# A change to a kernel

A Trainium2 kernel in raw Bass for eight cores. Each change is traced through the code before it is run; then its result is given, and at the end why.

## The inputs

From the reference program:

~~~python
kernel_name = 'mk_recurrent_d1_jaxref_1024_42d1f3'
def setup_inputs(seed: int = 0):
    np.random.seed(seed)
    _w = jnp.asarray
    def _L0_attn_setup():
        import jax, jax.numpy as jnp
        import numpy as np
        B, S, D, H = (4, 4096, 1024, 16)
        HD = D // H
        LN_EPS = 1e-05
        def _layernorm(y, gamma, beta):
            mu = jnp.mean(y, axis=-1, keepdims=True)
            var = jnp.mean(jnp.square(y - mu), axis=-1, keepdims=True)
            return (y - mu) * jax.lax.rsqrt(var + LN_EPS) * gamma + beta
        key = jax.random.key(seed)
        ks = jax.random.split(key, 6)
        s = 1.0 / np.sqrt(D)
        x = jax.random.normal(ks[0], (B, S, D), dtype=jnp.float32)
        decay = jnp.full((H,), 0.999, dtype=jnp.float32)
        Wq = jax.random.normal(ks[1], (D, D), dtype=jnp.float32) * s
        Wv = jax.random.normal(ks[2], (D, D), dtype=jnp.float32) * s
        Wo = jax.random.normal(ks[3], (D, D), dtype=jnp.float32) * s
        Wg = jax.random.normal(ks[4], (D, D), dtype=jnp.float32) * s
        ln_gamma = jnp.ones((D,), dtype=jnp.float32)
        ln_beta = jnp.zeros((D,), dtype=jnp.float32)
        return {'x': x, 'decay': decay, 'Wq': Wq, 'Wv': Wv, 'Wo': Wo, 'Wg': Wg, 'ln_gamma': ln_gamma, 'ln_beta': ln_beta}
    _L0_attn_in = _L0_attn_setup()
    def _L0_ffn_setup():
        import jax, jax.numpy as jnp
        import numpy as np
        D_IN, D_H, D_OUT = (1024, 1024, 1024)
        D_MOE = 4096
        N_EXPERTS = 8
        TOP_K = 2
        key = jax.random.key(seed)
        ks = jax.random.split(key, 10)
        s = lambda d: 1.0 / np.sqrt(d)
        x = jax.random.normal(ks[0], (2, 2048, D_IN), dtype=jnp.float32)
        W_in = jax.random.normal(ks[1], (D_IN, D_H), dtype=jnp.float32) * s(D_IN)
        b_in = jnp.zeros((D_H,), jnp.float32)
        W_gate = jax.random.normal(ks[2], (D_H, N_EXPERTS), dtype=jnp.float32) * s(D_H)
        b_gate = jnp.zeros((N_EXPERTS,), jnp.float32)
        W1 = jax.random.normal(ks[3], (N_EXPERTS, D_H, D_MOE), dtype=jnp.float32) * s(D_H)
        b1 = jnp.zeros((N_EXPERTS, D_MOE), jnp.float32)
        W2 = jax.random.normal(ks[4], (N_EXPERTS, D_MOE, D_H), dtype=jnp.float32) * s(D_MOE)
        b2 = jnp.zeros((N_EXPERTS, D_H), jnp.float32)
        W_out = jax.random.normal(ks[5], (D_H, D_OUT), dtype=jnp.float32) * s(D_H)
        b_out = jnp.zeros((D_OUT,), jnp.float32)
        return {'x': x, 'W_in': W_in, 'b_in': b_in, 'W_gate': W_gate, 'b_gate': b_gate, 'W1': W1, 'b1': b1, 'W2': W2, 'b2': b2, 'W_out': W_out, 'b_out': b_out}
    _L0_ffn_in = _L0_ffn_setup()
    _d = {
        "L0_attn_x": _L0_attn_in["x"],
        "L0_attn_decay": _L0_attn_in["decay"],
        "L0_attn_Wq": _L0_attn_in["Wq"],
        "L0_attn_Wv": _L0_attn_in["Wv"],
        "L0_attn_Wo": _L0_attn_in["Wo"],
        "L0_attn_Wg": _L0_attn_in["Wg"],
        "L0_attn_ln_gamma": _L0_attn_in["ln_gamma"],
        "L0_attn_ln_beta": _L0_attn_in["ln_beta"],
        "L0_ffn_W_in": _L0_ffn_in["W_in"],
        "L0_ffn_b_in": _L0_ffn_in["b_in"],
        "L0_ffn_W_gate": _L0_ffn_in["W_gate"],
        "L0_ffn_b_gate": _L0_ffn_in["b_gate"],
        "L0_ffn_W1": _L0_ffn_in["W1"],
        "L0_ffn_b1": _L0_ffn_in["b1"],
        "L0_ffn_W2": _L0_ffn_in["W2"],
        "L0_ffn_b2": _L0_ffn_in["b2"],
        "L0_ffn_W_out": _L0_ffn_in["W_out"],
        "L0_ffn_b_out": _L0_ffn_in["b_out"],
    }
    _x0 = _d["L0_attn_x"]
    _d["L0_attn_x"] = jax.random.normal(jax.random.fold_in(jax.random.key(seed), 1), (2, 8192, 1024), dtype=_x0.dtype)
    del _x0
    return _d
~~~

## The kernel

This version passes the check below. Parts that the changes do not touch are left out, as marked.

~~~python
import contextlib
import numpy as np
import ml_dtypes
from concourse import bacc
import concourse.bass as bass
import concourse.mybir as mybir
from concourse.bass_utils import run_bass_kernel_spmd
F32 = mybir.dt.float32
BF16 = mybir.dt.bfloat16
I32 = mybir.dt.int32
AF = mybir.ActivationFunctionType
ALU = mybir.AluOpType
AX = mybir.AxisListType
NCORES = 8
D = 1024
H = 16
HD = 64
DM = 4096
NE = 8
T = 2048
NT = T // 128
PRE = 6144
NPRE = PRE // 128
NJ = NT + NPRE
LN_EPS = 1e-5
NX = 8
NR = 33
NP1 = NT - NT // 4
CAP = 512
NS = (2 * T + NE * (CAP - 1)) // CAP
NB = NS * 4
ND = 3 + NPRE
OUT = 1.0e6
CONST_VALS = [0.0, 1.0, LN_EPS, -0.5, -1.0]
CK = {}
# ... lines 36 to 40 left out
NCK = sum(w for _, w in CK.values())
CT = {}
# ... lines 43 to 45 left out
NCT = sum(w for _, w in CT.values())
NCB = 4 * 128
PRE_BESIDE = {t: c for c, t in enumerate(t for t in range(NT) if t % 4)}
JOBS = [(True, 0), (True, 1)]
# ... lines 50 to 53 left out
        JOBS.append((False, PRE_BESIDE[_t]))
JOBS += [(False, c) for c in range(NP1, NPRE)]
OWN_JOB = {n: j for j, (own, n) in enumerate(JOBS) if own}
PRE_JOB = {n: j for j, (own, n) in enumerate(JOBS) if not own}
def prefix_upto(tau):
    return NP1 + -(-(NPRE - NP1) * (tau + 1) // NT)
WQ_AFTER, WG_AFTER, WO_AFTER = 18, 26, 34
def scale_group(j):
    return (0, 0) if j == 0 else ((j - 1) // 2 * 2 + 1, min((j - 1) // 2 * 2 + 2, NJ - 1))
def build_nc():
    nc = bacc.Bacc("TRN2", target_bir_lowering=False)
    def din(name, shape, dtype=F32):
        return nc.dram_tensor(name, list(shape), dtype, kind="ExternalInput").ap()
# ... lines 67 to 71 left out
    w_qd = din("w_qd", (128, 8 * D))
    w_vd = din("w_vd", (128, 8 * D))
    w_gd = din("w_gd", (128, 8 * D))
# ... lines 75 to 84 left out
    y_out = nc.dram_tensor("y_out", [T, D], F32, kind="ExternalOutput").ap()
    h_scr = nc.dram_tensor("h_scr", [T, D], BF16, kind="Internal").ap()
    s_scr = nc.dram_tensor("s_scr", [T, D], BF16, kind="Internal").ap()
    y_scr = nc.dram_tensor("y_scr", [NS * CAP, D], BF16, kind="Internal").ap()
    BASE = 16896
    def sb(name, shape, dtype, at):
        return nc.alloc_sbuf_tensor_at(name, list(shape), dtype, offset=BASE + at).ap()
    H1, H2, MID, LOW = 0, 65536, 131072, 163840
# ... lines 93 to 95 left out
    wv_t = sb("wv_t", (128, 8, D), BF16, H1 + 32768)
    win_t = sb("win_t", (128, 8, D), BF16, H1 + 49152)
    wo_t = sb("wo_t", (128, 8, D), BF16, H1 + 49152)
    wq_t = sb("wq_t", (128, 8, D), BF16, MID)
    wg_t = sb("wg_t", (128, 8, D), BF16, MID + 16384)
    xnT = sb("xnT", (128, NT, D), BF16, H2)
    v_all = sb("v_all", (128, NT, D), BF16, H2 + 32768)
    xst = [sb("xst%d" % i, (128, D), F32, H1 + 4096 * i) for i in range(NX)]
    xno = sb("xno", (128, D), BF16, LOW)
    xnp = [sb("xnp%d" % i, (128, D), BF16, LOW + 2048 + 2048 * i) for i in range(4)]
    hb = [sb("hb%d" % i, (128, D), BF16, LOW + 10240 + 2048 * i) for i in range(2)]
    hTb = sb("hTb", (128, D), BF16, LOW + 14336)
    b_in = sb("b_in", (128, D), F32, LOW + 26624)
    e_hi = sb("e_hi", (128, 256), BF16, LOW + 24576)
    e_lo = sb("e_lo", (128, 256), BF16, LOW + 25088)
    zd = sb("zd", (128, ND, 2 * H), BF16, LOW + 34816)
    ltab = sb("ltab", (128, H, 128), BF16, LOW + 38080)
# ... lines 113 to 122 left out
    def tcol(n, rows=128):
        return temp[0:rows, CT[n][0]:CT[n][0] + CT[n][1]]
    zexp, tdiff, tri, tpow = tcol("zexp"), tcol("tdiff"), tcol("tri"), tcol("tpow")
    eexp, emask = tcol("eexp"), tcol("emask")
    a_fm = sb("a_fm", (128, 8, 32), BF16, LOW + 10240)
    c0hi = sb("c0hi", (32, D), BF16, LOW + 6144)
    c0 = sb("c0", (32, D), BF16, LOW + 8192)
    cmask = sb("cmask", (128, D), F32, H1 + 16384)
    chi = sb("chi", (128, D), BF16, H1 + 20480)
    cgrp = [sb("cgrp%d" % g, (128, D), BF16, LOW + 18432 + 2048 * g) for g in range(2)]
    yb = sb("yb", (128, D), F32, LOW)
    y2 = sb("y2", (128, D), BF16, LOW + 4096)
    y2T = sb("y2T", (128, D), BF16, LOW + 6144)
    qb = [sb("qb%d" % i, (128, D), BF16, LOW + 8192 + 2048 * i) for i in range(2)]
# ... lines 137 to 141 left out
    def small(name, shape, dtype, until):
        n = int(np.prod(shape[1:])) * mybir.dt.size(dtype)
        a = sb(name, shape, dtype, off[0])
        off[0] = (off[0] + n + 31) & ~31
        assert off[0] <= until, name
        return a
    def rtab(name, shape, dtype=F32):
        return small(name, shape, dtype, H1 + 32768)
# ... lines 150 to 164 left out
    def rres(name, shape, dtype=F32):
        return small(name, shape, dtype, LOW + 44224)
# ... lines 167 to 194 left out
    def kept(name, shape, dtype):
        return small(name, shape, dtype, 212480)
# ... lines 197 to 208 left out
    def kcol(n):
        return keep[:, CK[n][0]:CK[n][0] + CK[n][1]]
# ... lines 211 to 217 left out
    ps_all = nc.alloc_psum_tensor("ps_all", [128, 4096], F32).ap()
    ps_bf = ps_all.bitcast(BF16)
    def bank(b, n=1):
        return ps_all[:, b * 512:(b + n) * 512]
    def bank_bf(b):
        return ps_bf[:, b * 1024:(b + 1) * 1024]
# ... lines 224 to 239 left out
    with stack:
        def sem(name):
            return stack.enter_context(nc.semaphore(name))
        s_keep, s_temp, s_bin, s_bf = sem("s_keep"), sem("s_temp"), sem("s_bin"), sem("s_bf")
        s_x = [sem("s_x%d" % i) for i in range(NX)]
        s_win = [sem("s_win%d" % i) for i in range(2)]
        s_wq, s_wv, s_wg, s_wo = [sem(n) for n in ("s_wq", "s_wv", "s_wg", "s_wo")]
        s_wgate, s_gb = sem("s_wgate"), sem("s_gb")
        s_hst = [sem("s_hst%d" % i) for i in range(2)]
        s_w1 = [sem("s_w1_%d" % i) for i in range(8)]
        s_w2 = [sem("s_w2_%d" % i) for i in range(8)]
        s_sst = sem("s_sst")
        s_hg, s_yst = sem("s_hg"), sem("s_yst")
        s_wout, s_bout = sem("s_wout"), sem("s_bout")
        s_xe = [sem("s_xe%d" % i) for i in range(4)]
# ... lines 255 to 258 left out
        p_xt, p_pre, p_prod, p_ht, p_lg = [sem(n) for n in ("p_xt", "p_pre", "p_prod", "p_ht", "p_lg")]
# ... lines 260 to 262 left out
        a_log, a_zd, a_lx, a_pv, a_phi, a_ev, a_ehi = [sem(n) for n in (
            "a_log", "a_zd", "a_lx", "a_pv", "a_phi", "a_ev", "a_ehi")]
        a_xt, a_q, a_ht, a_v, a_g = [sem(n) for n in ("a_xt", "a_q", "a_ht", "a_v", "a_g")]
# ... lines 266 to 269 left out
        v_dec, v_zero, v_zarg, v_lt, v_plo, v_pz, v_em, v_elo = [sem(n) for n in (
            "v_dec", "v_zero", "v_zarg", "v_lt", "v_plo", "v_pz", "v_em", "v_elo")]
        v_bs, v_ag, v_h = [sem(n) for n in ("v_bs", "v_ag", "v_h")]
# ... lines 273 to 279 left out
        blk = stack.enter_context(nc.Block())
        def job_rows(j):
            own, n = JOBS[j]
            return (x_own if own else x_pre)[n * 128:(n + 1) * 128, :]
        GROUP_AT = {4 * g - 3: g for g in range(1, 4)}
        order = [("i", tau) for tau in range(NT)] + [("v", tau) for tau in range(NT)]
        order += [("c", 0), ("q", 0), ("g", 0)]
        for tau in range(NT):
            if tau + 1 < NT:
                order.append(("q", tau + 1))
            if tau > 0:
                order.append(("o", tau - 1))
            if tau + 1 < NT:
# ... lines 293 to 298 left out
        def sync_program(e):
            e.dma_start(out=xst[0], in_=job_rows(0)).then_inc(s_x[0], 16)
            e.dma_start(out=bft, in_=bf_d).then_inc(s_bf, 16)
            for j in range(1, 3):
                e.dma_start(out=xst[j], in_=job_rows(j)).then_inc(s_x[j], 16)
            e.wait_ge(s_win[0], 16)
            e.dma_start(out=xst[3], in_=job_rows(3)).then_inc(s_x[3], 16)
            e.dma_start(out=b_in, in_=b_in_d).then_inc(s_bin, 16)
            for j in range(4, NX):
                e.dma_start(out=xst[j], in_=job_rows(j)).then_inc(s_x[j], 16)
            for j in range(NX, NJ):
                own, n = JOBS[j - NX]
                e.wait_ge(a_xo if own else a_xp, n + 1)
                e.dma_start(out=xst[j % NX], in_=job_rows(j)).then_inc(s_x[j % NX], 16)
            e.wait_ge(v_h, NT)
            e.dma_start(out=gamma_f, in_=gamma_d).then_inc(s_gb, 16)
            e.dma_start(out=beta_f, in_=beta_d).then_inc(s_gb, 16)
# ... lines 316 to 346 left out
        def gpsimd_program(e):
# ... lines 348 to 354 left out
            def row_scale(r, n, agg, count):
                m = done[0]
                h = 2 * (m % 2)
                e.wait_ge(agg, count)
                if m >= 2:
                    e.wait_ge(q_rs, m - 1)
                e.tensor_scalar(veps[:, h:h + n], mv[:, r:r + n, 1], LN_EPS, None, ALU.add).then_inc(q_eps, 1)
                e.wait_ge(q_eps, m + 1)
                e.tensor_tensor(rstd[:, r:r + n], veps[:, h:h + n],
                                neghalf.to_broadcast([128, n]), ALU.pow).then_inc(q_rs, 1)
                done[0] += 1
            def row_shift(r, n):
                e.wait_ge(q_rs, done[0])
                e.tensor_tensor(nmr[:, r:r + n], mv[:, r:r + n, 0], rstd[:, r:r + n], ALU.mult).then_inc(q_mu, 1)
                done[1] += 1
                e.wait_ge(q_mu, done[1])
                e.tensor_scalar(nmr[:, r:r + n], nmr[:, r:r + n], -1.0, None, ALU.mult).then_inc(q_nm, 1)
            j = 0
            while j < NJ:
                j0, j1 = scale_group(j)
                row_scale(j0 % NR, j1 - j0 + 1, v_ag, j1 + 1)
                row_shift(j0 % NR, j1 - j0 + 1)
                if j1 == 0:
                    e.dma_start(out=wv_t, in_=w_vd).then_inc(s_wv, 16)
                if j1 == WQ_AFTER:
                    e.wait_ge(v_lt, 1)
                    e.wait_ge(a_zd, 1)
                    e.dma_start(out=wq_t, in_=w_qd).then_inc(s_wq, 16)
                if j1 == WG_AFTER:
                    e.wait_ge(v_pz, 8)
                    e.wait_ge(v_elo, 1)
                    e.dma_start(out=wg_t, in_=w_gd).then_inc(s_wg, 16)
                if j1 == WO_AFTER:
                    e.wait_ge(p_prod, prod_no["i", NT - 1] + 1)
                    e.dma_start(out=wo_t, in_=w_od).then_inc(s_wo, 16)
                j = j1 + 1
            def first_w1(p):
                e.dma_start(out=w1h[:, p], in_=w1d[p * 128:p * 128 + 128, :]).then_inc(s_w1[p], 16)
            def first_w2(d):
                e.dma_start(out=w2h[:, d], in_=w2d[d * 128:d * 128 + 128, :]).then_inc(s_w2[d], 16)
            def gather(i):
                dst = hg0 if i == 0 else hg
                for tb in range(4):
                    e.indirect_dma_start(dst[:, tb], None, h_scr,
                                         bass.IndirectOffsetOnAxis(ap=tok[:, 4 * i + tb:4 * i + tb + 1], axis=0),
                                         bounds_check=last_t, oob_is_err=False).then_inc(s_hg, 16)
            e.wait_ge(a_xo, NT)
            e.wait_ge(a_xp, NPRE)
            for p in range(2):
                first_w1(p)
            for tau in range(NT):
                if tau == NT - 1:
                    e.wait_ge(s_hst[0], 16 * (NT // 2))
                    e.wait_ge(s_hst[1], 16 * (NT // 2))
                    e.wait_ge(p_prod, prod_no["g", NT - 1] + 1)
                    gather(0)
                row_scale((NJ + tau) % NR, 1, v_yag, tau + 1)
                if tau == 9:
                    e.wait_ge(v_tok, 1)
                    for p in range(3, 6):
# ... lines 415 to 460 left out
        def tensor_program(e):
            e.wait_ge(s_bf, 16)
            def transposes(dst_bank, src, done):
                for kc in range(8):
                    ins = e.transpose(bank_bf(dst_bank)[:, kc * 128:(kc + 1) * 128],
                                      src[:, kc * 128:(kc + 1) * 128], identb)
                ins.then_inc(done, 1)
            def product(b, lhs, w, done, first=True):
                for kc in range(8):
                    for hf in range(2):
                        ins = e.matmul(bank(b + hf), lhs[:, kc * 128:(kc + 1) * 128],
                                       w[:, kc, hf * 512:(hf + 1) * 512],
                                       start=(first and kc == 0), stop=(kc == 7))
                ins.then_inc(done, 1)
            def banks_of(w, tau):
                n = prod_no[w, tau]
                if n >= 2:
                    w0, tau0 = order[n - 2]
                    e.wait_ge(evicted[w0], tau0 + 1)
                return 4 + 2 * (n % 2)
            def project(w, tau, table):
                product(banks_of(w, tau), xnT[:, tau], table, p_prod)
            def rows_t(tau):
                e.wait_ge(a_xo, tau + 1)
                if tau > 0:
                    e.wait_ge(a_xt, tau)
                transposes(2, xno, p_xt)
            def h_t(tau):
                e.wait_ge(v_h, tau + 1)
                if tau > 0:
                    e.wait_ge(a_ht, tau)
                transposes(3, hb[tau % 2], p_ht)
            def logits(tau):
                e.wait_ge(a_ht, tau + 1)
                for kc in range(8):
                    ins = e.matmul(bank(1)[:, tau * NE:(tau + 1) * NE],
                                   hTb[:, kc * 128:(kc + 1) * 128], wgate[:, kc, :],
                                   start=(kc == 0), stop=(kc == 7))
                ins.then_inc(p_lg, 1)
            def prefix(c):
                e.wait_ge(a_xp, c + 1)
                for kc in range(8):
                    ins = e.matmul(bank(0)[:, kc * 32:(kc + 1) * 32], xnp[c % 4][:, kc * 128:(kc + 1) * 128],
                                   zd[:, 2 + NPRE - c, :], start=(c == 0 and kc == 0),
                                   stop=(c == NPRE - 1 and kc == 7))
                ins.then_inc(p_pre, 1)
            rows_t(0)
            e.wait_ge(s_wgate, 16)
            for tau in range(NT):
# ... lines 510 to 518 left out
                if tau >= 2:
                    logits(tau - 2)
                if tau == 2:
                    e.wait_ge(a_zd, 1)
                if tau - 1 in PRE_BESIDE:
                    prefix(PRE_BESIDE[tau - 1])
            e.wait_ge(s_wv, 16)
            done = NP1 - 1
            for tau in range(NT):
                project("v", tau, wv_t)
                if tau == 0:
                    h_t(NT - 1)
                    logits(NT - 2)
                if tau == 1:
                    logits(NT - 1)
                while done < prefix_upto(tau):
                    prefix(done)
                    done += 1
            e.wait_ge(v_elo, 1)
            def own_part(g):
                b = banks_of("c", g)
                for ts in range(max(4 * g - 1, 0), 4 * g + 3):
                    for hf in range(2):
                        e.matmul(bank(b + hf), zd[:, 2 + 4 * g - ts:6 + 4 * g - ts, :],
                                 v_all[:, ts, hf * 512:(hf + 1) * 512],
                                 start=(ts == max(4 * g - 1, 0)), stop=False)
            def before_part(g):
                b = 4 + 2 * (prod_no["c", g] % 2)
                if g == 0:
                    e.wait_ge(v_c0, 1)
                else:
                    e.wait_ge(v_cg, g)
                for table in (e_hi, e_lo):
                    for hf in range(2):
                        if g == 0:
                            ins = e.matmul(bank(b + hf), table[0:32, 0:128],
                                           c0[:, hf * 512:(hf + 1) * 512], start=False, stop=(table is e_lo))
                        else:
                            ins = e.matmul(bank(b + hf), table[:, 128:256],
                                           cgrp[(g - 1) % 2][:, hf * 512:(hf + 1) * 512],
                                           start=False, stop=(table is e_lo))
                ins.then_inc(p_prod, 1)
            own_part(0)
            e.wait_ge(a_af, 1)
            e.wait_ge(a_ht, NT)
            for kc in range(8):
                for hf in range(2):
                    ins = e.matmul(bank(2 + hf)[0:32, :], a_fm[:, kc, :],
                                   wv_t[:, kc, hf * 512:(hf + 1) * 512],
                                   start=(kc == 0), stop=(kc == 7))
            ins.then_inc(p_c0, 1)
            e.wait_ge(v_lt, 1)
            e.wait_ge(v_pz, 8)
            e.wait_ge(s_wq, 16)
            before_part(0)
            project("q", 0, wq_t)
            def state(tau):
                if tau == 0:
                    e.wait_ge(v_lg, 1)
                    e.wait_ge(a_af, 1)
                else:
                    e.wait_ge(v_y, tau)
                for h in range(H):
                    e.matmul(bank(h // 8)[:, (h % 8) * HD:(h % 8 + 1) * HD],
                             ltab[:, h, :], v_all[:, tau, h * HD:(h + 1) * HD],
                             start=(h % 8 == 0), stop=False)
                if tau % 4 == 0:
                    e.wait_ge(v_cg, tau // 4 + 1)
                for hf in range(2):
                    e.matmul(bank(hf), pz_hi[:, tau % 4, :],
                             cgrp[tau // 4 % 2][:, hf * 512:(hf + 1) * 512], start=False, stop=False)
                for hf in range(2):
                    ins = e.matmul(bank(hf), pz_lo[:, tau % 4, :],
                                   cgrp[tau // 4 % 2][:, hf * 512:(hf + 1) * 512], start=False, stop=True)
                ins.then_inc(p_st, 1)
            def ranks():
                e.wait_ge(v_c0, 1)
                e.wait_ge(v_asg, 1)
                e.matmul(bank(3)[:, 0:(NT + 1) * NE], utri, asg, start=True, stop=False)
                for ts in range(NT):
                    n = NT - ts
                    ins = e.matmul(bank(3)[:, (ts + 1) * NE:(NT + 1) * NE].rearrange("p (t n) -> p t n", n=NE),
                                   ones, asg[:, ts:ts + 1, :].to_broadcast([128, n, NE]),
                                   start=False, stop=(ts == NT - 1))
                ins.then_inc(p_rank, 1)
            def slots():
                e.wait_ge(v_oh, 1)
                for k in range(2 * NT):
                    ins = e.matmul(bank(3)[:, 256:256 + 2 * NB], lo1h[:, k, :],
                                   hi1h[:, k].rearrange("p a b -> p (a b)"),
                                   start=(k == 0), stop=(k == 2 * NT - 1))
                ins.then_inc(p_id, 1)
            e.wait_ge(s_wg, 16)
            project("g", 0, wg_t)
            e.wait_ge(s_wo, 16)
            def attend(tau):
                e.wait_ge(a_yt, tau + 1)
                product(banks_of("o", tau), y2T, wo_t, p_prod)
            def y_t(tau):
                if tau > 0:
                    e.wait_ge(a_yt, tau)
                else:
                    e.wait_ge(v_c0, 1)
                e.wait_ge(v_y2, tau + 1)
                transposes(2, y2, p_yt)
            for tau in range(NT - 1):
                state(tau)
                project("q", tau + 1, wq_t)
                if tau > 0:
                    attend(tau - 1)
                project("g", tau + 1, wg_t)
                if tau in GROUP_AT:
                    own_part(GROUP_AT[tau])
                    before_part(GROUP_AT[tau])
                if tau == 2:
                    ranks()
                if tau == 7:
                    slots()
                y_t(tau)
            sr = e.shape_register(0)
            width, one = e.alloc_register("width"), e.alloc_register("one")
            e.reg_mov(one, 1)
            def gather_transposes(i, tb):
                r = tr_no["g", i, tb]
                if r == 0:
                    e.wait_ge(a_yt, NT - 1)
                elif r == 1:
                    e.wait_ge(v_tok, 1)
                else:
                    e.wait_ge((a_tr, v_tr)[r % 2], r // 2)
                if tb == 0:
                    e.wait_ge(s_hg, 64 * (i + 1))
                transposes(2 + r % 2, (hg0 if i == 0 else hg)[:, tb], p_tr)
            def result_transposes(i, tb):
                r = tr_no["o", i, tb]
                e.wait_ge((a_tr, v_tr)[r % 2], r // 2)
                if tb == 0:
                    e.wait_ge(a_w2, 4 * (i + 1))
                    e.wait_ge(v_w2, 4 * (i + 1))
                for dt in range(8):
                    ins = e.transpose(bank_bf(2 + r % 2)[:, dt * 128:(dt + 1) * 128],
                                      yT[:, dt, tb * 128:(tb + 1) * 128], identb)
                ins.then_inc(p_tr, 1)
            state(NT - 1)
            attend(NT - 2)
            for tb in range(4):
                gather_transposes(0, tb)
            e.wait_ge(a_tr, 2)
            y_t(NT - 1)
            attend(NT - 1)
            e.wait_ge(v_tab, 1)
# ... lines 670 to 733 left out
        def scalar_program(e):
# ... lines 735 to 745 left out
            e.wait_ge(a_pv, 1)
            e.activation(phi, pval, AF.Copy).then_inc(a_phi, 1)
            def norm(j):
                own, n = JOBS[j]
                e.wait_ge(q_nm, (scale_group(j)[0] + 1) // 2 + 1)
                if own and n > 0:
                    e.wait_ge(p_xt, n)
                if not own and n >= 4:
                    e.wait_ge(p_pre, n - 3)
                e.activation(xno if own else xnp[n % 4], xst[j % NX], AF.Identity,
                             bias=nmr[:, j % NR:j % NR + 1], scale=rstd[:, j % NR:j % NR + 1]
                             ).then_inc(a_xo if own else a_xp, 1)
            def rows_t(tau):
                e.wait_ge(p_xt, tau + 1)
                e.activation(xnT[:, tau], bank_bf(2), AF.Copy).then_inc(a_xt, 1)
            def h_t(tau):
                e.wait_ge(p_ht, tau + 1)
                e.dma_start(out=h_scr[tau * 128:(tau + 1) * 128, :], in_=hb[tau % 2]).then_inc(s_hst[tau % 2], 16)
                if tau > 0:
                    e.wait_ge(p_lg, tau)
                e.activation(hTb, bank_bf(3), AF.Copy).then_inc(a_ht, 1)
            def take(w, tau, dst, fn, done):
                n = prod_no[w, tau]
                e.wait_ge(p_prod, n + 1)
                e.activation(dst, bank(4 + 2 * (n % 2), 2), fn).then_inc(done, 1)
            norm(0)
            rows_t(0)
            norm(1)
            for tau in range(NT):
# ... lines 775 to 778 left out
                if tau == 1:
                    e.wait_ge(v_zarg, 1)
                    e.wait_ge(v_zero, 2)
                    e.activation(zd[:, 3:, :], zarg, AF.Exp).then_inc(a_zd, 1)
                if tau in PRE_BESIDE:
                    norm(PRE_JOB[PRE_BESIDE[tau]])
                if tau >= 1:
                    h_t(tau - 1)
                if tau == 6:
                    e.wait_ge(v_em, 1)
                    e.activation(e_hi, emul, AF.Copy).then_inc(a_ehi, 1)
            done = NP1
            for tau in range(NT):
                while done < prefix_upto(tau):
                    norm(PRE_JOB[done])
                    done += 1
                    if tau == 0 and done == NP1 + 1:
                        h_t(NT - 1)
                take("v", tau, v_all[:, tau], AF.Copy, a_v)
            e.wait_ge(p_pre, NPRE)
            for i in range(2):
                e.wait_ge(s_hst[i], 16 * (NT // 2))
            e.activation(a_fm, bank(0)[:, 0:256], AF.Copy).then_inc(a_af, 1)
            e.wait_ge(p_c0, 1)
            e.activation(c0hi, bank(2, 2)[0:32, :], AF.Copy).then_inc(a_c0h, 1)
            def group(g):
                e.wait_ge(v_cm, g + 1)
                if g > 0:
                    e.wait_ge(v_cg, g)
                e.activation(chi, cmask, AF.Copy).then_inc(a_ch, 1)
            group(0)
            take("q", 0, qb[0], AF.Copy, a_q)
            take("g", 0, gb[0], AF.Silu, a_g)
            def attended(tau):
                if tau > 0:
                    e.wait_ge(s_sst, 16 * tau)
                take("o", tau, s_st, AF.Copy, a_s)
            def y_t(tau):
                e.wait_ge(p_yt, tau + 1)
                e.activation(y2T, bank_bf(2), AF.Copy).then_inc(a_yt, 1)
            for tau in range(NT):
                if tau + 1 < NT:
                    if tau >= 1:
                        e.wait_ge(v_y, tau)
                    take("q", tau + 1, qb[(tau + 1) % 2], AF.Copy, a_q)
                if tau > 0:
                    attended(tau - 1)
                if tau + 1 < NT:
                    if tau >= 1:
                        e.wait_ge(v_y2, tau)
                    take("g", tau + 1, gb[(tau + 1) % 2], AF.Silu, a_g)
                    if tau == 1:
                        e.wait_ge(v_dlt, 1)
                        e.activation(edl, dlt, AF.Exp).then_inc(a_edl, 1)
                    y_t(tau)
                    if tau in GROUP_AT:
                        group(GROUP_AT[tau])
            def gather_evict(i, tb):
                r = tr_no["g", i, tb]
                e.wait_ge(p_tr, r + 1)
                e.activation(hgT[:, :, tb * 128:(tb + 1) * 128],
                             bank_bf(2).rearrange("p (k t) -> p k t", k=8), AF.Copy).then_inc(a_tr, 1)
            def result_evict(i, tb):
                r = tr_no["o", i, tb]
                e.wait_ge(p_tr, r + 1)
                if i > 0:
                    e.wait_ge(s_yst, 16 * i)
                e.activation(ytm[:, tb], bank_bf(2), AF.Copy).then_inc(a_tr, 1)
            gather_evict(0, 0)
            gather_evict(0, 2)
# ... lines 849 to 870 left out
            for tau in range(NT + 1):
                if tau < NT:
                    e.wait_ge(p_mt, tau + 1)
                    if tau >= 2:
                        e.wait_ge(p_out, tau - 1)
                    e.activation(moeT[tau % 2], bank_bf(6 + tau % 2), AF.Copy).then_inc(a_mt, 1)
                if tau > 0:
                    u = tau - 1
# ... lines 879 to 882 left out
        def vector_program(e):
# ... lines 884 to 887 left out
            def ln_stats(j):
                e.wait_ge(s_x[j % NX], 16 * (j // NX + 1))
                if j >= 2:
                    e.wait_ge(v_ag, j - 1)
                for hf in range(2):
                    e.bn_stats(bst[j % 2][:, hf, :], xst[j % NX][:, hf * 512:(hf + 1) * 512]).then_inc(v_bs, 1)
                e.wait_ge(v_bs, 2 * (j + 1))
                e.bn_aggr(mv[:, j % NR, :], bst[j % 2]).then_inc(v_ag, 1)
            def h_rows(tau):
                n = prod_no["i", tau]
                e.wait_ge(p_prod, n + 1)
                if tau >= 2:
                    e.wait_ge(s_hst[tau % 2], 16 * (tau // 2))
                    e.wait_ge(p_ht, tau - 1)
                e.tensor_tensor(hb[tau % 2], bank(4 + 2 * (n % 2), 2), b_in, ALU.add).then_inc(v_h, 1)
            ln_stats(0)
            ln_stats(1)
            e.wait_ge(s_temp, 16)
            e.wait_ge(a_log, 2)
            for a in range(2):
                e.tensor_tensor(zarg.rearrange("p n (a h) -> p n a h", a=2)[:, :, a, :],
# ... lines 909 to 916 left out
            for tau in range(NT):
# ... lines 918 to 922 left out
                if tau == 3:
                    e.wait_ge(a_lx, H)
                    e.tensor_tensor(ltab, lexp, tri.unsqueeze(1).to_broadcast([128, H, 128]),
                                    ALU.mult).then_inc(v_lt, 1)
                if tau == 4:
                    e.wait_ge(a_phi, 1)
                    e.tensor_tensor(plo, pval, phi, ALU.subtract).then_inc(v_plo, 1)
                    e.wait_ge(v_plo, 1)
                    for t4 in range(4):
                        e.tensor_scalar(pz_hi[:, t4, :], phi, tmask[:, t4:t4 + 1], None,
                                        ALU.mult).then_inc(v_pz, 1)
                        e.tensor_scalar(pz_lo[:, t4, :], plo, tmask[:, t4:t4 + 1], None,
                                        ALU.mult).then_inc(v_pz, 1)
# ... lines 936 to 951 left out
            def group_rows(g):
                n = prod_no["c", g]
                e.wait_ge(p_prod, n + 1)
                if g > 0:
                    e.wait_ge(a_ch, g)
                    e.wait_ge(v_cg, g)
                e.tensor_tensor(cmask.rearrange("p (h n) -> p h n", h=H),
                                bank(4 + 2 * (n % 2), 2).rearrange("p (h n) -> p h n", h=H),
                                hmask.unsqueeze(2).to_broadcast([128, H, HD]), ALU.mult).then_inc(v_cm, 1)
            def group_split(g):
                e.wait_ge(a_ch, g + 1)
                if g > 1:
                    e.wait_ge(p_st, 4 * g - 4)
                e.scalar_tensor_tensor(cgrp[g % 2], chi, negdup, cmask, ALU.mult, ALU.add).then_inc(v_cg, 1)
            group_rows(0)
            group_split(0)
            def y_stats(tau):
                e.wait_ge(p_st, tau + 1)
                e.wait_ge(a_q, tau + 1)
                if tau > 0:
                    e.wait_ge(v_t2, tau)
                e.tensor_tensor(yb, qb[tau % 2], bank(0, 2), ALU.mult).then_inc(v_y, 1)
                e.wait_ge(v_y, tau + 1)
                if tau >= 2:
                    e.wait_ge(v_yag, tau - 1)
                for hf in range(2):
                    e.bn_stats(bst[tau % 2][:, hf, :], yb[:, hf * 512:(hf + 1) * 512]).then_inc(v_ybs, 1)
                e.wait_ge(v_ybs, 2 * (tau + 1))
                e.bn_aggr(mv[:, (NJ + tau) % NR, :], bst[tau % 2]).then_inc(v_yag, 1)
            def y_norm(tau):
                r = (NJ + tau) % NR
                e.wait_ge(v_yag, tau + 1)
                e.scalar_tensor_tensor(yb, yb, mv[:, r, 0:1], gamma_f,
                                       ALU.subtract, ALU.mult).then_inc(v_t1, 1)
                e.wait_ge(v_t1, tau + 1)
                e.wait_ge(q_rs, NJ // 2 + 1 + tau + 1)
                if tau > 0:
                    e.wait_ge(p_yt, tau)
                e.scalar_tensor_tensor(y2, yb, rstd[:, r:r + 1], beta_f,
                                       ALU.mult, ALU.add).then_inc(v_t2, 1)
                e.wait_ge(v_t2, tau + 1)
                e.wait_ge(a_g, tau + 1)
                e.tensor_tensor(y2, y2, gb[tau % 2], ALU.mult).then_inc(v_y2, 1)
            def rt(ins):
                rt.cnt += 1
                ins.then_inc(v_rt, 1)
                e.wait_ge(v_rt, rt.cnt)
            rt.cnt = 0
            def over_tiles(a):
                return a.unsqueeze(1).to_broadcast([128, NT, NE])
            def over_experts(a):
                return a.unsqueeze(2).to_broadcast([128, NT, NE])
            def best(src, mx, rank, oh):
                rt(e.tensor_reduce(mx, src, AX.X, ALU.max))
                rt(e.tensor_tensor(eqv, src, over_experts(mx), ALU.is_ge))
                rt(e.tensor_tensor(eqv, eqv, over_tiles(rev8), ALU.mult))
                rt(e.tensor_reduce(rank, eqv, AX.X, ALU.max))
                rt(e.tensor_tensor(oh, eqv, over_experts(rank), ALU.is_equal))
            def choose():
                e.wait_ge(v_lg, 1)
                best(lg, m1, r1, oh1)
                rt(e.scalar_tensor_tensor(lg2, oh1, -1e30, lg, ALU.mult, ALU.add))
                best(lg2, m2, r2, oh2)
                rt(e.memset(asg[:, NT, :], 0.0))
                e.tensor_tensor(asg[:, 0:NT, :], oh1, oh2, ALU.add).then_inc(v_asg, 1)
                e.tensor_tensor(dlt, m2, m1, ALU.subtract).then_inc(v_dlt, 1)
            def shares():
                e.wait_ge(a_edl, 1)
                rt(e.tensor_scalar(den, edl, 1.0, None, ALU.add))
                rt(e.reciprocal(rw1, den))
                rt(e.tensor_tensor(rw2, rw1, edl, ALU.mult))
# ... lines 1023 to 1049 left out
            def one_hots_low():
                rt(e.tensor_tensor(lo1h, iota_b.unsqueeze(1).to_broadcast([128, 2 * NT, 128]),
                                   lof.unsqueeze(2).to_broadcast([128, 2 * NT, 128]), ALU.is_equal))
            def one_hots_high():
                rt(e.tensor_tensor(hi1h[:, :, 0, :], iota_b[:, 0:NB].unsqueeze(1).to_broadcast([128, 2 * NT, NB]),
                                   hif.unsqueeze(2).to_broadcast([128, 2 * NT, NB]), ALU.is_equal))
                rt(e.tensor_tensor(hi1h[:, :, 1, :], hi1h[:, :, 0, :],
                                   tau2.unsqueeze(2).to_broadcast([128, 2 * NT, NB]), ALU.mult))
                e.tensor_scalar(hi1h[:, :, 0, :], hi1h[:, :, 0, :], pcol1, None, ALU.mult).then_inc(v_oh, 1)
# ... lines 1059 to 1083 left out
            def tokens():
                e.wait_ge(p_id, 1)
                low, high = bank(3)[:, 256:256 + NB], bank(3)[:, 256 + NB:256 + 2 * NB]
                rt(e.tensor_scalar(tk_e, low, 0.0, OUT, ALU.is_equal, ALU.mult))
                rt(e.tensor_scalar(tk_t, high, 128.0, -1.0, ALU.mult, ALU.add))
                rt(e.tensor_tensor(tk_t, tk_t, low, ALU.add))
                e.tensor_tensor(tok, tk_t, tk_e, ALU.add).then_inc(v_tok, 1)
# ... lines 1091 to 1105 left out
            e.wait_ge(s_gb, 32)
            e.wait_ge(v_ag, NJ)
            e.wait_ge(a_xo, NT)
            e.wait_ge(a_xp, NPRE)
            e.wait_ge(q_nm, NJ // 2 + 1)
            for tau in range(NT - 1):
                y_stats(tau)
                if tau == 0:
                    choose()
                if tau == 2:
                    shares()
                if tau == 3:
                    places()
                if tau == 4:
                    step_tables()
                if tau == 5:
                    one_hots_low()
                if tau == 6:
                    one_hots_high()
                if tau == 8:
                    tokens()
                y_norm(tau)
                if tau in GROUP_AT:
                    group_rows(GROUP_AT[tau])
                if tau - 1 in GROUP_AT:
                    group_split(GROUP_AT[tau - 1])
            y_stats(NT - 1)
            def gather_evict(i, tb):
                r = tr_no["g", i, tb]
                e.wait_ge(p_tr, r + 1)
                e.tensor_copy(hgT[:, :, tb * 128:(tb + 1) * 128],
                              bank_bf(3).rearrange("p (k t) -> p k t", k=8)).then_inc(v_tr, 1)
            def result_evict(i, tb):
                r = tr_no["o", i, tb]
                e.wait_ge(p_tr, r + 1)
                if i > 0:
                    e.wait_ge(s_yst, 16 * i)
                e.tensor_copy(ytm[:, tb], bank_bf(3)).then_inc(v_tr, 1)
# ... lines 1144 to 1170 left out
            def combine(tau):
                b = tau % 4
                e.wait_ge(s_g1[b], 16 * (tau // 4 + 1))
                if tau > 0:
                    e.wait_ge(v_moe, tau)
                e.tensor_scalar(mt1, yg1[b], rw1[:, tau:tau + 1], None, ALU.mult).then_inc(v_mt1, 1)
                e.wait_ge(s_g2[b], 16 * (tau // 4 + 1))
                if tau >= 2:
                    e.wait_ge(p_mt, tau - 1)
                e.wait_ge(v_mt1, tau + 1)
                e.scalar_tensor_tensor(moe[tau % 2], yg2[b], rw2[:, tau:tau + 1], mt1,
                                       ALU.mult, ALU.add).then_inc(v_moe, 1)
            def finish_rows(tau):
                b = tau % 4
                e.wait_ge(a_sg, tau + 1)
                e.wait_ge(s_se[b], 16 * (tau // 4 + 1))
                if tau >= 2:
                    e.wait_ge(s_out[tau % 2], 16 * (tau // 2))
                e.tensor_tensor(ob[tau % 2], gsl[tau % 2], se[b], ALU.mult).then_inc(v_gs, 1)
                e.wait_ge(s_xe[b], 16 * (tau // 4 + 1))
                e.wait_ge(v_gs, tau + 1)
                e.tensor_tensor(ob[tau % 2], ob[tau % 2], xe[b], ALU.add).then_inc(v_o, 1)
# ... lines 1193 to 1205 left out
def _prep_inputs(inp):
# ... lines 1207 to 1209 left out
    def kmajor(w):
        return np.ascontiguousarray(w.reshape(8, 128, -1).transpose(1, 0, 2)).reshape(128, -1)
# ... lines 1212 to 1226 left out
    def put(table, cols, name, value):
        table[:, cols[name][0]:cols[name][0] + cols[name][1]] = value
    def row(v):
        return np.asarray(v, f).reshape(1, -1)
# ... lines 1231 to 1241 left out
    put(keep, CK, "tau2", row(np.tile(np.arange(NT), 2)))
# ... lines 1243 to 1254 left out
    shared = {
# ... lines 1256 to 1264 left out
        "b_in_d": np.tile(np.asarray(inp["L0_ffn_b_in"], f).reshape(1, D), (128, 1)),
        "b_out_d": np.asarray(inp["L0_ffn_b_out"], f).reshape(1, D).copy(),
        "gamma_d": np.tile(np.asarray(inp["L0_attn_ln_gamma"], f).reshape(1, D), (128, 1)),
        "beta_d": np.tile(np.asarray(inp["L0_attn_ln_beta"], f).reshape(1, D), (128, 1)),
        "keep_d": keep,
        "temp_d": temp,
        "bf_d": np.concatenate([np.eye(128), np.ones((128, 128)), s[:, None] < s[None, :],
                                np.tile(s.reshape(1, 128), (128, 1))], axis=1).astype(bf),
# ... lines 1273 to 1284 left out
def kernel(**inputs):
    in_maps = _prep_inputs(inputs)
    nc = build_nc()
    res = run_bass_kernel_spmd(nc, in_maps, core_ids=list(range(NCORES)))
    out = np.empty((2, 8192, D), np.float32)
    for k in range(NCORES):
        b, s0 = k // 4, (k % 4) * T
        out[b, s0:s0 + T] = np.asarray(res.results[k]["y_out"], np.float32)
    return out
~~~

## The check

Each version is built for the chip and then run in the instruction-level simulator with its race detector on. The run must end, and the outputs must be finite and agree with the reference within bounds. A version can fail by a data race, a semaphore race, a deadlock, NaN or inf, wrong values, a read of memory that it has not written, or a refusal by the build. The simulator fills memory that was never written with NaN and refuses most reads of bytes that still belong to an earlier tile.

## Change 1, to the kernel above

~~~diff
--- before.py
+++ after.py
@@ -57,7 +57,6 @@
 PRE_JOB = {n: j for j, (own, n) in enumerate(JOBS) if not own}
 def prefix_upto(tau):
     return NP1 + -(-(NPRE - NP1) * (tau + 1) // NT)
-WQ_AFTER, WG_AFTER, WO_AFTER = 18, 26, 34
 def scale_group(j):
     return (0, 0) if j == 0 else ((j - 1) // 2 * 2 + 1, min((j - 1) // 2 * 2 + 2, NJ - 1))
 def build_nc():
@@ -103,7 +102,7 @@
     xst = [sb("xst%d" % i, (128, D), F32, H1 + 4096 * i) for i in range(NX)]
     xno = sb("xno", (128, D), BF16, LOW)
     xnp = [sb("xnp%d" % i, (128, D), BF16, LOW + 2048 + 2048 * i) for i in range(4)]
-    hb = [sb("hb%d" % i, (128, D), BF16, LOW + 10240 + 2048 * i) for i in range(2)]
+    hb = [sb("hb%d" % i, (128, D), BF16, LOW + (10240, 12288, 18432, 20480)[i]) for i in range(4)]
     hTb = sb("hTb", (128, D), BF16, LOW + 14336)
     b_in = sb("b_in", (128, D), F32, LOW + 26624)
     e_hi = sb("e_hi", (128, 256), BF16, LOW + 24576)
@@ -126,7 +125,7 @@
     eexp, emask = tcol("eexp"), tcol("emask")
     a_fm = sb("a_fm", (128, 8, 32), BF16, LOW + 10240)
     c0hi = sb("c0hi", (32, D), BF16, LOW + 6144)
-    c0 = sb("c0", (32, D), BF16, LOW + 8192)
+    c0 = sb("c0", (32, D), BF16, LOW + 12288)
     cmask = sb("cmask", (128, D), F32, H1 + 16384)
     chi = sb("chi", (128, D), BF16, H1 + 20480)
     cgrp = [sb("cgrp%d" % g, (128, D), BF16, LOW + 18432 + 2048 * g) for g in range(2)]
@@ -245,7 +244,7 @@
         s_win = [sem("s_win%d" % i) for i in range(2)]
         s_wq, s_wv, s_wg, s_wo = [sem(n) for n in ("s_wq", "s_wv", "s_wg", "s_wo")]
         s_wgate, s_gb = sem("s_wgate"), sem("s_gb")
-        s_hst = [sem("s_hst%d" % i) for i in range(2)]
+        s_hst = [sem("s_hst%d" % i) for i in range(4)]
         s_w1 = [sem("s_w1_%d" % i) for i in range(8)]
         s_w2 = [sem("s_w2_%d" % i) for i in range(8)]
         s_sst = sem("s_sst")
@@ -283,7 +282,7 @@
             return (x_own if own else x_pre)[n * 128:(n + 1) * 128, :]
         GROUP_AT = {4 * g - 3: g for g in range(1, 4)}
         order = [("i", tau) for tau in range(NT)] + [("v", tau) for tau in range(NT)]
-        order += [("c", 0), ("q", 0), ("g", 0)]
+        order += [("q", 0), ("c", 0), ("g", 0)]
         for tau in range(NT):
             if tau + 1 < NT:
                 order.append(("q", tau + 1))
@@ -302,9 +301,8 @@
             for j in range(1, 3):
                 e.dma_start(out=xst[j], in_=job_rows(j)).then_inc(s_x[j], 16)
             e.wait_ge(s_win[0], 16)
-            e.dma_start(out=xst[3], in_=job_rows(3)).then_inc(s_x[3], 16)
             e.dma_start(out=b_in, in_=b_in_d).then_inc(s_bin, 16)
-            for j in range(4, NX):
+            for j in range(3, NX):
                 e.dma_start(out=xst[j], in_=job_rows(j)).then_inc(s_x[j], 16)
             for j in range(NX, NJ):
                 own, n = JOBS[j - NX]
@@ -369,22 +367,27 @@
                 done[1] += 1
                 e.wait_ge(q_mu, done[1])
                 e.tensor_scalar(nmr[:, r:r + n], nmr[:, r:r + n], -1.0, None, ALU.mult).then_inc(q_nm, 1)
+            def eighth(home, src, k, done):
+                e.dma_start(out=home[:, k], in_=src[:, k * D:(k + 1) * D]).then_inc(done, 16)
             j = 0
             while j < NJ:
                 j0, j1 = scale_group(j)
                 row_scale(j0 % NR, j1 - j0 + 1, v_ag, j1 + 1)
                 row_shift(j0 % NR, j1 - j0 + 1)
-                if j1 == 0:
-                    e.dma_start(out=wv_t, in_=w_vd).then_inc(s_wv, 16)
-                if j1 == WQ_AFTER:
-                    e.wait_ge(v_lt, 1)
-                    e.wait_ge(a_zd, 1)
-                    e.dma_start(out=wq_t, in_=w_qd).then_inc(s_wq, 16)
-                if j1 == WG_AFTER:
-                    e.wait_ge(v_pz, 8)
-                    e.wait_ge(v_elo, 1)
-                    e.dma_start(out=wg_t, in_=w_gd).then_inc(s_wg, 16)
-                if j1 == WO_AFTER:
+                n = (j1 + 1) // 2
+                if n < 8:
+                    eighth(wv_t, w_vd, n, s_wv)
+                elif n < 16:
+                    if n == 8:
+                        e.wait_ge(v_lt, 1)
+                        e.wait_ge(a_zd, 1)
+                    eighth(wq_t, w_qd, n - 8, s_wq)
+                elif n < 24:
+                    if n == 16:
+                        e.wait_ge(v_pz, 8)
+                        e.wait_ge(v_elo, 1)
+                    eighth(wg_t, w_gd, n - 16, s_wg)
+                if n == NJ // 2:
                     e.wait_ge(p_prod, prod_no["i", NT - 1] + 1)
                     e.dma_start(out=wo_t, in_=w_od).then_inc(s_wo, 16)
                 j = j1 + 1
@@ -404,8 +407,8 @@
                 first_w1(p)
             for tau in range(NT):
                 if tau == NT - 1:
-                    e.wait_ge(s_hst[0], 16 * (NT // 2))
-                    e.wait_ge(s_hst[1], 16 * (NT // 2))
+                    for i in range(4):
+                        e.wait_ge(s_hst[i], 16 * (NT // 4))
                     e.wait_ge(p_prod, prod_no["g", NT - 1] + 1)
                     gather(0)
                 row_scale((NJ + tau) % NR, 1, v_yag, tau + 1)
@@ -489,7 +492,7 @@
                 e.wait_ge(v_h, tau + 1)
                 if tau > 0:
                     e.wait_ge(a_ht, tau)
-                transposes(3, hb[tau % 2], p_ht)
+                transposes(3, hb[tau % 4], p_ht)
             def logits(tau):
                 e.wait_ge(a_ht, tau + 1)
                 for kc in range(8):
@@ -522,7 +525,7 @@
                     e.wait_ge(a_zd, 1)
                 if tau - 1 in PRE_BESIDE:
                     prefix(PRE_BESIDE[tau - 1])
-            e.wait_ge(s_wv, 16)
+            e.wait_ge(s_wv, 8 * 16)
             done = NP1 - 1
             for tau in range(NT):
                 project("v", tau, wv_t)
@@ -558,7 +561,8 @@
                                            cgrp[(g - 1) % 2][:, hf * 512:(hf + 1) * 512],
                                            start=False, stop=(table is e_lo))
                 ins.then_inc(p_prod, 1)
-            own_part(0)
+            e.wait_ge(s_wq, 8 * 16)
+            project("q", 0, wq_t)
             e.wait_ge(a_af, 1)
             e.wait_ge(a_ht, NT)
             for kc in range(8):
@@ -569,9 +573,8 @@
             ins.then_inc(p_c0, 1)
             e.wait_ge(v_lt, 1)
             e.wait_ge(v_pz, 8)
-            e.wait_ge(s_wq, 16)
+            own_part(0)
             before_part(0)
-            project("q", 0, wq_t)
             def state(tau):
                 if tau == 0:
                     e.wait_ge(v_lg, 1)
@@ -608,7 +611,7 @@
                                    hi1h[:, k].rearrange("p a b -> p (a b)"),
                                    start=(k == 0), stop=(k == 2 * NT - 1))
                 ins.then_inc(p_id, 1)
-            e.wait_ge(s_wg, 16)
+            e.wait_ge(s_wg, 8 * 16)
             project("g", 0, wg_t)
             e.wait_ge(s_wo, 16)
             def attend(tau):
@@ -623,6 +626,8 @@
                 transposes(2, y2, p_yt)
             for tau in range(NT - 1):
                 state(tau)
+                if tau > 0:
+                    y_t(tau - 1)
                 project("q", tau + 1, wq_t)
                 if tau > 0:
                     attend(tau - 1)
@@ -634,7 +639,6 @@
                     ranks()
                 if tau == 7:
                     slots()
-                y_t(tau)
             sr = e.shape_register(0)
             width, one = e.alloc_register("width"), e.alloc_register("one")
             e.reg_mov(one, 1)
@@ -660,6 +664,7 @@
                                       yT[:, dt, tb * 128:(tb + 1) * 128], identb)
                 ins.then_inc(p_tr, 1)
             state(NT - 1)
+            y_t(NT - 2)
             attend(NT - 2)
             for tb in range(4):
                 gather_transposes(0, tb)
@@ -760,7 +765,7 @@
                 e.activation(xnT[:, tau], bank_bf(2), AF.Copy).then_inc(a_xt, 1)
             def h_t(tau):
                 e.wait_ge(p_ht, tau + 1)
-                e.dma_start(out=h_scr[tau * 128:(tau + 1) * 128, :], in_=hb[tau % 2]).then_inc(s_hst[tau % 2], 16)
+                e.dma_start(out=h_scr[tau * 128:(tau + 1) * 128, :], in_=hb[tau % 4]).then_inc(s_hst[tau % 4], 16)
                 if tau > 0:
                     e.wait_ge(p_lg, tau)
                 e.activation(hTb, bank_bf(3), AF.Copy).then_inc(a_ht, 1)
@@ -796,9 +801,10 @@
                         h_t(NT - 1)
                 take("v", tau, v_all[:, tau], AF.Copy, a_v)
             e.wait_ge(p_pre, NPRE)
-            for i in range(2):
-                e.wait_ge(s_hst[i], 16 * (NT // 2))
+            for i in range(4):
+                e.wait_ge(s_hst[i], 16 * (NT // 4))
             e.activation(a_fm, bank(0)[:, 0:256], AF.Copy).then_inc(a_af, 1)
+            take("q", 0, qb[0], AF.Copy, a_q)
             e.wait_ge(p_c0, 1)
             e.activation(c0hi, bank(2, 2)[0:32, :], AF.Copy).then_inc(a_c0h, 1)
             def group(g):
@@ -807,7 +813,6 @@
                     e.wait_ge(v_cg, g)
                 e.activation(chi, cmask, AF.Copy).then_inc(a_ch, 1)
             group(0)
-            take("q", 0, qb[0], AF.Copy, a_q)
             take("g", 0, gb[0], AF.Silu, a_g)
             def attended(tau):
                 if tau > 0:
@@ -817,6 +822,8 @@
                 e.wait_ge(p_yt, tau + 1)
                 e.activation(y2T, bank_bf(2), AF.Copy).then_inc(a_yt, 1)
             for tau in range(NT):
+                if tau > 0:
+                    y_t(tau - 1)
                 if tau + 1 < NT:
                     if tau >= 1:
                         e.wait_ge(v_y, tau)
@@ -830,7 +837,6 @@
                     if tau == 1:
                         e.wait_ge(v_dlt, 1)
                         e.activation(edl, dlt, AF.Exp).then_inc(a_edl, 1)
-                    y_t(tau)
                     if tau in GROUP_AT:
                         group(GROUP_AT[tau])
             def gather_evict(i, tb):
@@ -896,10 +902,10 @@
             def h_rows(tau):
                 n = prod_no["i", tau]
                 e.wait_ge(p_prod, n + 1)
-                if tau >= 2:
-                    e.wait_ge(s_hst[tau % 2], 16 * (tau // 2))
-                    e.wait_ge(p_ht, tau - 1)
-                e.tensor_tensor(hb[tau % 2], bank(4 + 2 * (n % 2), 2), b_in, ALU.add).then_inc(v_h, 1)
+                if tau >= 4:
+                    e.wait_ge(s_hst[tau % 4], 16 * (tau // 4))
+                    e.wait_ge(p_ht, tau - 3)
+                e.tensor_tensor(hb[tau % 4], bank(4 + 2 * (n % 2), 2), b_in, ALU.add).then_inc(v_h, 1)
             ln_stats(0)
             ln_stats(1)
             e.wait_ge(s_temp, 16)
@@ -1110,6 +1116,7 @@
             e.wait_ge(q_nm, NJ // 2 + 1)
             for tau in range(NT - 1):
                 y_stats(tau)
+                y_norm(tau)
                 if tau == 0:
                     choose()
                 if tau == 2:
@@ -1124,7 +1131,6 @@
                     one_hots_high()
                 if tau == 8:
                     tokens()
-                y_norm(tau)
                 if tau in GROUP_AT:
                     group_rows(GROUP_AT[tau])
                 if tau - 1 in GROUP_AT:
~~~

### Trace

1. The diff, in order.
- `WQ_AFTER, WG_AFTER, WO_AFTER` go.
- `hb` gets four slots at LOW+10240, 12288, 18432, 20480.
- `c0` moves from LOW+8192 to LOW+12288.
- `s_hst` becomes four semaphores.
- `order` swaps ("c",0) and ("q",0).
- Sync loads `xst[3]` after `b_in`.
- GpSimd loads wv, wq and wg in eighths and wo at n == NJ//2; its `s_hst` waits change.
- PE: `hb[tau % 4]`, weight waits of 128, q0 before the c0 matmuls, `own_part(0)` after them, `y_t(tau - 1)` after `state(tau)`.
- ACT: four stores' semaphores, q0 taken after `a_af`, `y_t(tau - 1)` first in each trip.
- DVE: `h_rows` with four slots, `y_norm` directly after `y_stats`.

2. Weight eighths. Groups are (0), (1,2), ..., (61,62), (63,63), so j1 = 0, 2, ..., 62, 63 and n = (j1+1)//2 = 0, 1, ..., 31, 32, each once. wv takes n 0..7, wq 8..15, wg 16..23; wo fires only at n = 32 = NJ//2. `home[:, k]` and `src[:, k*D:(k+1)*D]` are both (128, 1024), and the F32 to BF16 cast is issued from GpSimd, where the Trainium skill's DMA page places casts. Eight DMAs give 8*16 = 128, the value PE waits for; only the full total is waited on, so partial counts from interleaved DMAs cannot mislead. `s_wo` still has one DMA and a wait of 16.

3. Do the eighths start too early? wq now starts at j1 = 16 instead of 18, behind the same `v_lt` and `a_zd` waits; wg starts at j1 = 32, later than 26, behind `v_pz` 8 and `v_elo`. The waits precede each table's first eighth, and later eighths are issued by the same queue after them. With two or so jobs a trip, `v_ag` 17 is reached near tau 6 on DVE, past the printed table work of tau 3 and 4. Exact residents of MID are in lines left out. wv goes to H1+32768, beyond xst (H1 to H1+32768). Nothing printed breaks here.

4. Can GpSimd's waits lock? `v_lt` is raised at DVE trip 3 and `a_zd` at ACT trip 1, both needing only early jobs. wo's wait on p_prod for ("i",15) comes at job 63, in the v phase. PE's wait for s_wv 128 needs n = 7, jobs 13 and 14, done inside the i phase. s_wq ends at n = 15, s_wg at 23, neither depends on q0 or g0. No cycle.

5. hb slots. tau = 4 writes slot 0 after `s_hst[0]` 16 (store 0) and `p_ht` >= 1 (transpose 0). tau = 15 writes slot 3 after `s_hst[3]` 48 (stores 3, 7, 11) and `p_ht` 12. Each semaphore ends at 64 = 16*(NT//4), which ACT and GpSimd wait for. First trips 0..3 need no wait.

6. hb[2] and hb[3] cover LOW+18432..22528, exactly `cgrp[0]` and `cgrp[1]`. Could `group_split(0)` overwrite rows still being read? It waits `a_ch` 1; ACT raises that after `h_t(15)` waited `p_ht` 16 and after all four `s_hst` waits. PE transposes and store DMAs are therefore complete. What else uses 18432..22528 during the i phase is in partly left out lines; gamma, beta, ltab and zd lie elsewhere or must coexist with cgrp, so the long-lived ones are clear of it.

7. c0 at LOW+12288..14336. Its earlier tenant hb[1] is finished by the `s_hst` waits, which precede `a_c0h` on ACT, the input of the (left out) DVE step. `a_fm` is 8*32*2 = 512 bytes, 10240..10752, disjoint. `qb[0]` is 8192..10240, now free of c0, so taking q0 early overwrites only xnp[3]; ACT has waited `p_pre` NPRE before. `qb[1]` is 10240..12288, disjoint from c0. If `gb[0]` starts at 12288 (line left out), its first write waits p_prod 35, g0; before_part(0) precedes g0 on PE and the skill's TensorE page says matmuls complete in program order, so c0's reader is done.

8. Product numbers: i 0..15, v 16..31, q0 32, c0 33, g0 34, q1 35, g1 36, q2 37, o0 38, g2 39, c1 40. PE issues q0, own_part(0) and before_part(0), g0: the same order. q0 uses banks 4,5 after v14's eviction; c0 uses 6,7 after v15's, and `before_part` computes 4+2*(33%2) = 6 as well. `own_part(0)` reads v_all 0..2, covered by a_v 16. g0 returns to banks 4,5 after `a_q` 1. q1 takes 6,7 after c0's eviction, which group_rows(0) makes.

9. ACT start: a_af, take q0 (p_prod 33), p_c0, c0hi, group(0), g0. PE: q0 issues before waiting a_af, then raises p_c0, then c0 through v_c0. DVE group_rows(0) waits p_prod 34. Each wait is met by an earlier item. Banks 2,3 for the c0 matmuls remain behind a_af and `a_ht` 16.

10. The rotated `y_t`. Trip 0: PE state(0), q1, g1. DVE y_stats(0), y_norm(0) needing a_g 1 and q_rs 34, then choose. Trip 1: state(1) waits v_y 1; y_t(0) waits v_y2 1 and v_c0; q2; attend(0) waits a_yt 1; g2; c1. ACT trip 1: y_t(0), q2, o0, g2, edl (v_dlt was raised in choose), group(1). DVE trip 1: y_norm(1) waits p_yt 1, raised after state(1), then group_rows(1) waits p_prod 41. Trip 2: state(2), y_t(1) with v_y2 2; DVE y_norm(2) needs p_yt 2 and a_g 3; shares needs a_edl, done. ranks needs v_asg from trip 0. The chain advances.

11. Middle trips: o1, n = 42, waits c1's eviction, v_cm 2, made by DVE after y_norm(1), which needs nothing later. group_split(1) in trip 2 gets a_ch 2 from ACT trip 1, so state(4)'s `v_cg` 2 arrives. slots in PE trip 7 needs v_oh from DVE trip 6; y_norm(6) there needs p_yt 6, from y_t(5) after state(6). tokens in trip 8 follows p_id. GpSimd's v_tok wait at tau 9 comes after row_scale 9, whose v_yag 10 DVE raises after tokens.

12. Buffers of the rotation. y2T is rewritten by ACT after p_yt; PE issued attend(tau-2) in the trip before y_t(tau-1), so its reads are complete. y2 is rewritten after `p_yt` tau. qb and gb keep `v_y` and `v_y2`. Bank 2 keeps the a_yt wait; banks 0,1 keep v_y.

13. End: state(15), y_t(14) needs v_y2 15 and a_yt 14; attend(14) needs a_yt 15 from ACT's trip 15, where `tau > 0` runs y_t(14) before attended(14). gather_transposes(0,0) waits a_yt 15, then a_tr 2 leads to y_t(15), whose a_yt 15 and v_y2 16 follow; y_norm(15), left out, needs p_yt 15, supplied. Each y_t runs once.

14. Weighing: no fault follows from the printed lines. The riskiest new access is the write of hb[2] and hb[3] over cgrp's bytes, closed by ACT's four `s_hst` waits before a_ch; early tenants there and MID's residents stay unseen. Forecast: it should pass.

Verdict before the run: it passes the check (chance of passing: 86 in 100).

### Result

The version passed the check. It also gave the right result on a Trainium2 chip.

## Why change 1 passed

A near version read memory that it had not written, or went out of bounds:

~~~text
RuntimeError: Attempt to read data for sbuf tensor qb0_102 (id: 59) accessed memory that's potentially conflicting with
  - c0_94 (line 90, 
~~~

From that version to this one:

~~~diff
--- before.py
+++ after.py
@@ -126,5 +126,5 @@
     a_fm = sb("a_fm", (128, 8, 32), BF16, LOW + 10240)
     c0hi = sb("c0hi", (32, D), BF16, LOW + 6144)
-    c0 = sb("c0", (32, D), BF16, LOW + 8192)
+    c0 = sb("c0", (32, D), BF16, LOW + 12288)
     cmask = sb("cmask", (128, D), F32, H1 + 16384)
     chi = sb("chi", (128, D), BF16, H1 + 20480)
~~~

The change takes the first query block early. On ScalarE, `take("q", 0, qb[0], AF.Copy, a_q)` now stands ahead of `e.wait_ge(p_c0, 1)`, so `qb[0]` is filled before `c0hi`, and hence before the `c0` made from it.

`qb[0]` covers LOW+8192 to LOW+10240. `c0` is (32, D) in BF16, 2048 bytes per partition, and formerly had the same range. What keeps the new order right is `c0 = sb("c0", (32, D), BF16, LOW + 12288)`.

The near version differs only in leaving `c0` at LOW+8192. There `c0` lands on partitions 0 to 31 of `qb[0]` while that block still awaits its reader; the only reader in the printed lines is `e.tensor_tensor(yb, qb[tau % 2], bank(0, 2), ALU.mult)`, at tau 0. The message names `qb0` as read and `c0` as conflicting. The rule comes from the message and the check: most reads of bytes that another tensor has since written are refused.

The older kernel shared the bytes safely. PE ran `before_part(0)`, the reader of `c0`, before `project("q", 0, wq_t)`, and ScalarE took q0 after `group(0)`.

At 12288 the earlier tenant is `hb[1]`. Its stores are closed by the four `s_hst` waits, its transposes by `e.wait_ge(a_ht, NT)` before the matmuls that raise `p_c0`.

The trace in hindsight. The forecast was right. Step 7 decided it: it notes that `qb[0]` is "now free of c0", with both ranges right. Step 14 ranks `hb[2]` and `hb[3]` over `cgrp` as riskiest, whereas the near version broke on `c0` and `qb[0]`.



Step 7 credits the `s_hst` waits for `hb[1]`, and that holds: ScalarE issues each store only after `e.wait_ge(p_ht, tau + 1)`, so a finished store implies a finished transpose of the same rows. PE's wait on `a_ht` closes the transposes a second time. The address of `gb[0]` in step 7, the early tenants of `cgrp` in step 6, MID's residents in step 3 and `y_norm(15)` in step 13 rest on left-out lines. The pass, with the right result on a chip, shows that none of these did harm in this version.

To carry over. When a write into a buffer is moved ahead of another tensor's write and last read while its own reader stays behind them, compare the byte ranges of the two: if the new order is to stay, an overlap that the old order made safe must be given separate bytes.
